# A change to a kernel

A Trainium2 kernel in raw Bass. Each change is traced through the code before it is run; then its result is given, and at the end why.

## The inputs

The reference program's inputs, by name, type and shape:

~~~text
x: float32 [6250, 128]
src: int32 [206250]
dst: int32 [206250]
edge_attr_96: float32 [206250, 96]
L0_gnn_W1l: float32 [128, 128]
L0_gnn_b1l: float32 [128]
L0_gnn_W1r: float32 [128, 128]
L0_gnn_b1r: float32 [128]
L0_gnn_a1: float32 [4, 32]
L0_gnn_c1: float32 [128]
L0_gnn_g1: float32 [128]
L0_gnn_be1: float32 [128]
L0_gnn_W2l: float32 [128, 128]
L0_gnn_b2l: float32 [128]
L0_gnn_W2r: float32 [128, 128]
L0_gnn_b2r: float32 [128]
L0_gnn_a2: float32 [4, 32]
L0_gnn_c2: float32 [128]
L0_gnn_g2: float32 [128]
L0_gnn_be2: float32 [128]
L0_gnn_W3l: float32 [128, 128]
L0_gnn_b3l: float32 [128]
L0_gnn_W3r: float32 [128, 128]
L0_gnn_b3r: float32 [128]
L0_gnn_a3: float32 [1, 128]
L0_gnn_c3: float32 [128]
L0_gnn_g3: float32 [128]
L0_gnn_be3: float32 [128]
L1_gnn_u: float32 [64, 64]
L1_gnn_W1: float32 [288, 256]
L1_gnn_b1: float32 [256]
L1_gnn_gamma: float32 [256]
L1_gnn_beta: float32 [256]
L1_gnn_W2: float32 [256, 128]
L1_gnn_b2: float32 [128]
~~~

## The kernel

This version passes the check below. Parts that the changes do not touch are left out, as marked.

~~~python
import concourse.bass as bass
from concourse import mybir
from contextlib import ExitStack
F32 = mybir.dt.float32
I32 = mybir.dt.int32
BF16 = mybir.dt.bfloat16
ALU = mybir.AluOpType
ACT = mybir.ActivationFunctionType
AX = mybir.AxisListType
P = 128
N_NODES = 6250
N_EDGES = 206250
F = 128
HEADS = 4
D_EDGE = 96
D_GRAPH = 64
HIDDEN = 256
N_GRAPHS = 64
LAYERS = 3
EPS = 1e-5
SLOPE = 0.2
BIG = 1e30
TILES = 26
CHUNK = TILES * P
N_CHUNKS = -(-N_EDGES // CHUNK)
E_PAD = N_CHUNKS * CHUNK
LAST_EDGE = N_EDGES - 1 - (N_CHUNKS - 1) * CHUNK
NO_NODE = 100000
GROUPS = [range(a, min(a + 4, TILES)) for a in range(0, TILES, 4)]
NG = len(GROUPS)
PACE = 8
PAUSES = range(PACE, TILES, PACE)
STEPS = sorted({PACE * b - 1 for b in range(1, len(PAUSES) + 1)} | {g[-1] + 1 for g in GROUPS})
SETS = [range(a, b) for a, b in zip([0] + STEPS[:-1], STEPS)]
SET_OF = [m for m, tiles in enumerate(SETS) for t in tiles]
PAUSE_FOR = {t: [m for m, tiles in enumerate(SETS) if max(t - PACE - 1, 0) <= tiles[-1] < t - 1] for t in PAUSES}
SUMS_AT = {2: (0,), 3: (1, 2), 4: (3, 4), 5: (5, 6)}
EA_CUTS = {3: range(0, 9), 4: range(9, 18), 5: range(18, TILES)}
LH = TILES * HEADS
SQ = 32
LP = SQ * HEADS
NB = 5
NROWS = NB * P
ROUNDS = -(-(N_NODES + P) // NROWS)
N_PAD = ROUNDS * NROWS
EMPTY_BASE = N_PAD - P
LAST_P = (N_NODES - (ROUNDS - 1) * NROWS) // NB
assert LAST_P * NB == N_NODES - (ROUNDS - 1) * NROWS
MAX_ITEMS = N_CHUNKS + N_NODES // P
MAX_ITEMS += MAX_ITEMS % 2
MIN_PAIRS, MAX_PAIRS = N_CHUNKS // 2, MAX_ITEMS // 2
assert N_CHUNKS % 2 == 0
XW = F + HEADS
PARTS = 3
M_ALPHA, M_ONE, M_MAX = F, F + HEADS, F + HEADS + 1
MSG = M_MAX + HEADS
C_ACC, C_DEN, C_CNT, C_EA = HEADS, HEADS + F, 2 * HEADS + F, 2 * HEADS + F + 1
ROW_L = C_CNT
ROW = C_EA + D_EDGE
ITEM_DMAS = 4
XL_FREE = NB * 5 * XW
S_FREE = TILES * P
DIGIT = 128
X_BUFS = 4
BLOCKS = ROUNDS * NB
SETUP_ROW_STEPS = 10
TURN_STEPS = 18
RSQRT_BITS = float(0x5F3759DF)
def gnn_program(nc, x, x_t, edges_t, dst_rows, dst, edge_attr, node_id, Wl, bl, Wr, br, att, c, g, be,
                u, W1, b1, gamma, beta, W2, b2, out):
    ctx = ExitStack()
    with ctx:
        def sb(name, shape, dt=F32):
            return ctx.enter_context(nc.sbuf_tensor(name, shape, dt))
        def sem(name):
            return ctx.enter_context(nc.semaphore(name))
        def sems(name, n):
            return [sem(f"{name}{i}") for i in range(n)]
        def scratch(name, shape, dt=F32):
            return nc.dram_tensor(name, shape, dt, kind="Internal").ap()
        xl_tab = [scratch(f"xl_tab{l}", (N_PAD, XW)) for l in range(LAYERS)]
        xr_tab = [scratch(f"xr_tab{l}", (N_PAD, XW)) for l in range(LAYERS)]
        state = [scratch(f"state{l}", (N_PAD, ROW if l == 0 else ROW_L)) for l in range(LAYERS)]
        item_tab = scratch("item_tab", (MAX_ITEMS, 2), I32)
        digit_tab = scratch("digit_tab", (2, N_CHUNKS, CHUNK), BF16)
# ... lines 86 to 121 left out
        edges = sb("edges", [P, 2, 3, TILES], I32)
        idx, dst_e, dst_next = edges[:, :, 0, :], edges[:, :, 1, :], edges[:, :, 2, :]
        dst_r = sb("dst_r", [LP, 2, P], I32)
        node_row = sb("node_row", [P, 2, P])
        xr_w = sb("xr_w", [P, 2, XW])
        xl_g = sb("xl_g", [P, 2, TILES, XW])
        ea = sb("ea", [P, 2, TILES, D_EDGE])
        st_old = sb("st_old", [P, 2, ROW])
# ... lines 130 to 137 left out
        S = sb("S", [P, 2, TILES, P])
        ST = sb("ST", [P, TILES, P])
# ... lines 140 to 169 left out
        def blocks(flat, at, width=F):
            return flat[:, at:at + NB * width].rearrange("p (j f) -> p j f", j=NB)
        s_flat = S[:, :, :, :].rearrange("p a t n -> p (a t n)")
        xl_flat = xl_g[:, :, :, :].rearrange("p a t f -> p (a t f)")
        ea_flat = ea[:, :, :, :].rearrange("p a t f -> p (a t f)")
        msg_flat = msg[:, :, :].rearrange("p t n -> p (t n)")
# ... lines 176 to 226 left out
        b_lr = s_flat[0:PARTS, F:F + b_all].rearrange("a (l s f) -> a l s f", l=LAYERS, s=2)
        b_rest = s_flat[0:PARTS, F + b_all:F + 2 * b_all]
        def b_rest_of(parts):
            return s_flat[0:parts, F + b_all:F + b_all + LAYERS * F].rearrange("p (l f) -> p l f", l=LAYERS)
        b_cut = s_flat[0:PARTS, F + 2 * b_all:F + 4 * b_all].bitcast(BF16)
        all_dst = xl_flat[0:2 * N_CHUNKS, XL_FREE:XL_FREE + CHUNK // 2].bitcast(I32)
        all_digit = msg_flat[0:2 * N_CHUNKS, 0:CHUNK // 2].bitcast(I32)
        all_digits = [s_flat[0:2 * N_CHUNKS, S_FREE + w * (CHUNK // 4):S_FREE + (w + 1) * (CHUNK // 4)].bitcast(BF16) for w in range(2)]
        bn = sb("bn", [P, 8, 2])
        bn_sum = sb("bn_sum", [P, 2, 4])
        PS = ctx.enter_context(nc.psum_tensor("PS", [P, 8, 512], F32))
        flat = PS[:, :, :].rearrange("p b n -> p (b n)")
        zp = [flat[:, b * 1024:(b + 1) * 1024].rearrange("p (t f) -> p t f", t=4)[:, :, 0:XW] for b in range(2)]
        lt_ps = PS[:, 4, 0:P]
        spread_ps = [PS[:, 6 + b, :] for b in range(2)]
        mb_ps = PS[:, 4, P:P + LP]
        agg_ps = PS[:, 5, 0:MSG]
        t_lr_ps = PS[:, 5, 0:2 * XW]
        t_hT_ps = PS[:, 5, 2 * XW:2 * XW + P]
        ea_ps = PS[:, 5, MSG:MSG + D_EDGE]
        sums_ps = PS[:, 5, 0:MSG + D_EDGE]
        hT_ps = flat[:, 0:NROWS]
        eT_ps = flat[0:D_EDGE, 1024:1024 + NROWS]
        out_ps = [flat[:, q * 1024:q * 1024 + NROWS] for q in range(2)]
        weights_in = sem("weights_in")
        consts_in = sem("consts_in")
        ident_zero = sem("ident_zero")
        ident_made = sem("ident_made")
        ones_made = sem("ones_made")
        lohi_in = sem("lohi_in")
        dst_in = sem("dst_in")
        digits_made = sem("digits_made")
        digits_out = sem("digits_out")
        tab_bc = sem("tab_bc")
        table_made = sem("table_made")
        table_out = sem("table_out")
        table_in = sem("table_in")
        setup = sem("setup")
        rows_made = sem("rows_made")
        idx_loaded = sems("idx_loaded", 2)
        item_loaded = sems("item_loaded", 2)
        ea_loaded = sems("ea_loaded", 2)
        ea_read = sem("ea_read")
        state_loaded = sems("state_loaded", 2)
        state_stored = sem("state_stored")
        gathered = sems("gathered", len(SETS) - 1)
        last_gathered = sems("last_gathered", 2)
        spacer = sem("spacer")
        negdst_done = sem("negdst_done")
        flag_done = sems("flag_done", 5)
        spread = sem("spread")
        spread_read = sem("spread_read")
        onehotT_done = sem("onehotT_done")
        onehot_done = sems("onehot_done", NG)
        expanded = sems("expanded", NG)
        z_done = sems("z_done", NG)
        logit_done = sems("logit_done", NG)
        logitT_done = sem("logitT_done")
        runs_done = sem("runs_done")
        open_done = sem("open_done")
        openmax_done = sem("openmax_done")
        carry_done = sem("carry_done")
        carryT_done = sem("carryT_done")
        up_done = sem("up_done")
        segmax_done = sem("segmax_done")
        segmaxT_done = sem("segmaxT_done")
        shifted_done = sem("shifted_done")
        alpha_done = sem("alpha_done")
        msg_done = sems("msg_done", NG)
        agg_done = sem("agg_done")
        merge_step = sem("merge_step")
        dmax_done = sem("dmax_done")
        rescale_done = sem("rescale_done")
        scaled_done = sem("scaled_done")
        item_done = sem("item_done")
        consts_made = sem("consts_made")
        x_loaded = sems("x_loaded", X_BUFS)
        st_loaded = sems("st_loaded", 2)
        n_stored = sems("n_stored", 2)
        ln_step = sem("ln_step")
        n_mean = sem("n_mean")
        n_sq = sem("n_sq")
        n_var = sem("n_var")
        n_std = sem("n_std")
        n_norm = sem("n_norm")
        n_T = sem("n_T")
        n_Tc = sem("n_Tc")
        n_prod = sem("n_prod")
        n_copied = sem("n_copied")
        n_first = sem("n_first")
        logit_step = sem("logit_step")
        n_made = sem("n_made")
        turn_normed = sem("turn_normed")
        turn_xl = sem("turn_xl")
        turn_rest = sem("turn_rest")
        fx_loaded = sems("fx_loaded", 2)
        h_step = sem("h_step")
        h_mean = sem("h_mean")
# ... lines 325 to 344 left out
        out_made = sem("out_made")
        out_stored = sems("out_stored", 2)
        block = ctx.enter_context(nc.Block())
        NODE_STORES = 3
        WEIGHT_DMAS = 5 * LAYERS + 3
        CONST_DMAS = LAYERS + 2 * LAYERS + 8
        LN_STEPS, LOGIT_STEPS, H_STEPS, X1_STEPS, O_STEPS = 5, 4, 4, 3, 2
        stored_value = 16 * NODE_STORES
        def rounds_of(ap, r):
            return ap[bass.ds(r * NROWS, NROWS), :].rearrange("(p j) f -> p j f", j=NB)
        def over_blocks(ap):
            return ap.unsqueeze(1).to_broadcast([P, NB, ap.shape[1]])
        def over_features(ap, n=F):
            return ap.unsqueeze(2).to_broadcast([P, NB, n])
        def by_tile(ap):
            return ap.rearrange("p (h t) -> p t h", h=HEADS)[:, 0:TILES, :]
        class Chain:
            def __init__(self, eng, step_sem, base=0):
                self.eng, self.sem, self.base, self.n = eng, step_sem, base, 0
            def did(self, instruction):
                instruction.then_inc(self.sem, 1)
                self.n += 1
                return self.n
            def link(self, instruction):
                n = self.did(instruction)
                self.eng.wait_ge(self.sem, self.base + n)
        def rounds(eng, lags, step):
            lag = max(lags)
            def steps(i, n):
                step(*[(2 * i + n - a, (n - a) % 2, i + ((n - a) // 2 + 1)) if n >= a and (lag <= n < lag + 2 or n - a < ROUNDS) else None
                       for a in lags])
            pairs = (ROUNDS - lag) // 2
            for n in range(lag):
                steps(0, n)
            with eng.Fori(0, pairs) as i:
                for n in range(lag, lag + 2):
                    steps(i, n)
            for n in range(lag + 2 * pairs, ROUNDS + lag):
                steps(0, n)
        def pipeline(eng, stage, pairs, last_pair, step):
            def item(i, q):
                return q, pairs * (2 * stage) + 2 * i + (q + 1), pairs * stage + i + 1
            def turned(i, q):
                return item(i, q) if stage < LAYERS - 1 else None
            step(None, None, item(0, 0), None)
            step(item(0, 0), None, item(0, 1), None)
# ... lines 391 to 400 left out
        def _(sp):
            def load_x(r):
                sp.dma_start(x_T[r % X_BUFS], x_t[r]).then_inc(x_loaded[r % X_BUFS], 16)
# ... lines 404 to 442 left out
            for at in (N_PAD - 2 * P, N_PAD - P):
                sp.dma_start(state[LAYERS - 1][at:at + P, :], t_new[:, :]).then_inc(table_out, 16)
                for l in range(1, LAYERS):
                    sp.dma_start(xl_tab[l][at:at + P, :], t_new[:, 0:XW]).then_inc(table_out, 16)
            pairs = sp.value_load(pairs_i[0:1, 1:2], min_val=MIN_PAIRS, max_val=MAX_PAIRS)
            last_pair = sp.value_load(pairs_i[0:1, 2:3], min_val=MIN_PAIRS - 1, max_val=MAX_PAIRS - 1)
            def load_round(at):
                r, q, use = at
                sp.dma_start(n_x[q], rounds_of(x, r)).then_inc(fx_loaded[q], 16)
                sp.dma_start(n_st[q][:, :, 0:ROW_L], rounds_of(state[LAYERS - 1], r)).then_inc(st_loaded[q], 16)
                sp.dma_start(n_st[q][:, :, ROW_L:ROW], rounds_of(state[0], r)[:, :, ROW_L:ROW]).then_inc(st_loaded[q], 16)
            def store_round(r):
                q = r % 2
                sp.wait_ge(n_made, r + 1)
                sp.dma_start(rounds_of(xl_tab[0], r), n_lr[q][:, :, 0, :]).then_inc(n_stored[q], 16)
                sp.dma_start(rounds_of(xr_tab[0], r), n_lr[q][:, :, 1, :]).then_inc(n_stored[q], 16)
                sp.wait_ge(n_first, r + 1)
                sp.dma_start(rounds_of(state[0], r), n_new[:, q, :, :]).then_inc(n_stored[q], 16)
            def load_item(k, q, stage, with_window=True):
                ch = sp.value_load(tab[0:1, bass.ds(2 * k, 1)], min_val=0, max_val=N_CHUNKS - 1)
                base = sp.value_load(tab[0:1, bass.ds(2 * k + 1, 1)], min_val=0, max_val=EMPTY_BASE)
                sp.dma_start(edges[:, q, :, :].rearrange("p w t -> p (w t)"), edges_t[bass.ds(ch, 1), :, :].rearrange("a p n -> (a p) n")).then_inc(idx_loaded[q], 16)
                sp.dma_start(dst_r[:, q, :], dst_rows[bass.ds(ch, 1), :, :].rearrange("a r e -> (a r) e")).then_inc(item_loaded[q], 16)
                sp.dma_start(digits[:, q, :], digit_tab[:, bass.ds(ch, 1), :].rearrange("w a e -> w (a e)")).then_inc(item_loaded[q], 16)
                nodes = node_id[bass.ds(base, P)]
                sp.dma_start(node_row[:, q, :], nodes.rearrange("(a p) -> a p", a=1).to_broadcast([P, P])).then_inc(item_loaded[q], 16)
                if with_window:
                    load_window(base, q, stage)
                return base
            def load_window(base, q, stage):
                sp.dma_start(xr_w[:, q, :], xr_tab[stage][bass.ds(base, P), :]).then_inc(item_loaded[q], 16)
            def chunk(k):
                return sp.value_load(tab[0:1, bass.ds(2 * k, 1)], min_val=0, max_val=N_CHUNKS - 1)
            def load_attributes(ch, q, tiles):
                a, b = tiles[0], tiles[-1] + 1
                sp.dma_start(ea[:, q, a:b, :].rearrange("p t f -> p (t f)"),
                             edge_attr[bass.ds(ch, 1), :, a * D_EDGE:b * D_EDGE].rearrange("a p n -> (a p) n")).then_inc(ea_loaded[q], 16)
            def window(k):
                return sp.value_load(tab[0:1, bass.ds(2 * k + 1, 1)], min_val=0, max_val=EMPTY_BASE)
            def store_turned(k, stage, before):
                base = window(k)
                sp.wait_ge(n_copied, before + k + (BLOCKS + 1))
                sp.dma_start(xl_tab[stage + 1][bass.ds(base, P), :], t_lr[:, 0, :]).then_inc(turn_xl, 16)
                sp.dma_start(xr_tab[stage + 1][bass.ds(base, P), :], t_lr[:, 1, :]).then_inc(turn_rest, 16)
                sp.wait_ge(n_made, before + k + (ROUNDS + 1))
                sp.sem_inc(spacer, 1)
                sp.wait_ge(n_first, before + k + (ROUNDS + 1))
                sp.dma_start(state[stage + 1][bass.ds(base, P), :], t_new[:, :]).then_inc(turn_rest, 16)
            windows = []
            for r in range(ROUNDS):
# ... lines 493 to 495 left out
                if r == 0:
                    sp.wait_ge(table_out, 112)
                    sp.dma_start(tab[:, :], item_tab.rearrange("(a k) w -> a (k w)", a=1)).then_inc(table_in, 16)
                    sp.wait_ge(digits_made, 4)
                    sp.sem_inc(spacer, 1)
                    for w in range(2):
                        sp.dma_start(digit_tab[w].rearrange("c (h e) -> (c h) e", h=2), all_digits[w]).then_inc(digits_out, 16)
                if r == 3:
                    sp.wait_ge(table_in, 16)
                    sp.sem_inc(spacer, 1)
                    sp.wait_ge(digits_out, 32)
                    windows.extend(load_item(q, q, 0, with_window=False) for q in range(2))
            for q in range(2):
                sp.wait_ge(n_stored[q], stored_value * (ROUNDS // 2 + 1))
            for stage in range(LAYERS):
                first, turns = stage == 0, stage < LAYERS - 1
                before = pairs * (2 * stage)
                if not first:
                    sp.wait_ge(turn_rest, before * 32 + 32)
                for q in range(2):
                    load_window(windows[q], q, stage)
                    if first:
                        ch = chunk(q)
                        for tiles in EA_CUTS.values():
                            load_attributes(ch, q, tiles)
                sp.dma_start(st_old[:, 0, 0:ROW if first else ROW_L], state[stage][bass.ds(windows[0], P), :]).then_inc(state_loaded[0], 16)
                def item_step(k, q, behind):
                    here, ahead = window(k), window(k + 1)
                    sp.wait_ge(onehot_done[NG - 1], (before + k + 1) * 2)
                    sp.sem_inc(spacer, 1)
                    sp.wait_ge(logit_done[NG - 1], (before + k + 1) * 3)
                    sp.sem_inc(spacer, 1)
                    load_item(k + 2, q, stage)
                    if turns and behind:
                        store_turned(k - 1, stage, before)
                    if first:
                        ch = chunk(k + 2)
                        for m, tiles in enumerate(EA_CUTS.values()):
                            sp.wait_ge(ea_read, k * len(EA_CUTS) + (m + 1))
                            load_attributes(ch, q, tiles)
                    sp.wait_ge(item_done, before + k + 1)
                    sp.dma_start(state[stage][bass.ds(here, P), :], st_new[:, q, 0:ROW if first else ROW_L]).then_inc(state_stored, 16)
                    sp.wait_ge(state_stored, (before + k + 1) * 16)
                    sp.dma_start(st_old[:, 1 - q, 0:ROW if first else ROW_L], state[stage][bass.ds(ahead, P), :]).then_inc(state_loaded[1 - q], 16)
                item_step(0, 0, False)
                item_step(1, 1, True)
# ... lines 542 to 545 left out
                for q in range(2):
# ... lines 547 to 550 left out
                    if turns:
                        sp.wait_ge(onehot_done[NG - 1], (before + k + 1) * 2)
                        sp.sem_inc(spacer, 1)
                        sp.wait_ge(logit_done[NG - 1], (before + k + 1) * 3)
                        sp.sem_inc(spacer, 1)
                        windows.append(load_item(q, q, stage + 1, with_window=False))
                        store_turned(k - 1, stage, before)
                    sp.wait_ge(item_done, before + k + 1)
                    sp.dma_start(state[stage][bass.ds(here, P), :], st_new[:, q, 0:ROW if first else ROW_L]).then_inc(state_stored, 16)
                    if q == 0:
                        sp.wait_ge(state_stored, (before + k + 1) * 16)
                        sp.dma_start(st_old[:, 1, 0:ROW if first else ROW_L], state[stage][bass.ds(ahead, P), :]).then_inc(state_loaded[1], 16)
                if turns:
                    store_turned(k, stage, before)
                sp.wait_ge(state_stored, (before + k + 1) * 16)
            def last_step(ahead, behind):
                if ahead:
                    if behind:
                        sp.wait_ge(x1_ready, behind[0] + 1)
                    load_round(ahead)
            rounds(sp, (0, 2), last_step)
            def out_step(at):
                r, q, use = at
                sp.wait_ge(out_made, r + 1)
                sp.dma_start(rounds_of(out, r), o_out[q]).then_inc(out_stored[q], 16)
            with sp.Fori(0, ROUNDS // 2 - 1) as i:
                for q in range(2):
                    out_step((2 * i + q, q, i + 1))
            out_step((ROUNDS - 2, 0, ROUNDS // 2))
            sp.wait_ge(out_made, ROUNDS)
            sp.dma_start(out[(ROUNDS - 1) * NROWS:N_NODES, :].rearrange("(p j) f -> p j f", j=NB),
                         o_out[1][0:LAST_P, :, :]).then_inc(out_stored[1], 16)
            for q in range(2):
                sp.wait_ge(out_stored[q], 16 * (ROUNDS // 2 + 1))
        @block.gpsimd
        def _(pool):
            pool.memset(ident[:, :], 0.0).then_inc(ident_zero, 1)
            pool.iota(k_col[:, :], [[0, 1]], base=0, channel_multiplier=1,
                      allow_small_or_imprecise_dtypes=True).then_inc(rows_made, 1)
            pool.wait_ge(ident_zero, 1)
            pool.affine_select(out=ident[:, :], in_=ident[:, :], compare_op=ALU.not_equal, fill=1.0, base=0,
                               pattern=[[-1, P]], channel_multiplier=1).then_inc(ident_made, 1)
            pool.wait_ge(table_made, 1)
            pairs = pool.value_load(pairs_i[0:1, 1:2], min_val=MIN_PAIRS, max_val=MAX_PAIRS)
            for stage in range(LAYERS):
                if stage == 0:
                    for q in range(2):
                        pool.wait_ge(n_stored[q], stored_value * (ROUNDS // 2 + 1))
                else:
                    pool.wait_ge(turn_xl, pairs * (2 * stage * 16) + 16)
                pool.sem_inc(spacer, 1)
                with pool.Fori(0, pairs) as i:
                    for q in range(2):
                        pool.wait_ge(idx_loaded[q], (pairs * stage + i + 1) * 16)
                        v = pairs * (2 * stage) + 2 * i + (q + 1)
                        for t in range(TILES):
                            for m in PAUSE_FOR.get(t, ()):
                                pool.wait_ge(gathered[m], v * (16 * len(SETS[m])))
                                pool.sem_inc(spacer, 1)
                            if t % 4 == 0:
                                pool.wait_ge(msg_done[t // 4], v)
                                pool.sem_inc(spacer, 1)
                            pool.indirect_dma_start(xl_g[:, q, t, :], None, xl_tab[stage][:, :],
                                                    bass.IndirectOffsetOnAxis(idx[:, q, t:t + 1], 0))\
                                .then_inc(last_gathered[q] if SET_OF[t] == len(SETS) - 1 else gathered[SET_OF[t]], 16)
        @block.tensor
        def _(pe):
            for g in range(NG):
                pe.sem_inc(msg_done[g], 2)
            pe.wait_ge(ones_made, 1)
            pe.wait_ge(setup, SETUP_ROW_STEPS)
            pe.matmul(flat[:, 0:2 * N_CHUNKS], ones[0:1, :], tab_row[:, :, :].rearrange("a w c -> a (w c)"),
                      start=True, stop=True).then_inc(tab_bc, 1)
            pe.wait_ge(table_made, 1)
            pairs = pe.value_load(pairs_i[0:1, 1:2], min_val=MIN_PAIRS, max_val=MAX_PAIRS)
            last_pair = pe.value_load(pairs_i[0:1, 2:3], min_val=MIN_PAIRS - 1, max_val=MAX_PAIRS - 1)
            pe.wait_ge(ident_made, 1)
            pe.wait_ge(consts_made, 1)
            for r in range(ROUNDS):
                pe.wait_ge(x_loaded[r % X_BUFS], 16 * (r // X_BUFS + 1))
                for j in range(NB):
                    block = r * NB + j
                    if block >= 8:
                        pe.wait_ge(n_copied, block - 7)
                    pe.matmul(PS[:, block % 8, 0:2 * XW], x_T[r % X_BUFS][:, j * P:(j + 1) * P], w_lr[:, 0, :, :].rearrange("p s f -> p (s f)"),
                              start=True, stop=True).then_inc(n_prod, 1)
            pe.wait_ge(consts_made, 2)
            for stage in range(LAYERS):
                def pe_step(opens, closes, begins, turned):
                    def turn_rows():
                        q, v, use = turned
                        pe.wait_ge(turn_normed, v)
                        pe.transpose(t_hT_ps, t_norm[:, :], ident[:, :]).then_inc(n_T, 1)
                    def turn_products():
                        q, v, use = turned
                        pe.wait_ge(n_Tc, v)
                        pe.matmul(t_lr_ps, ones_h[:, :], b_parts[:, stage + 1, :, :].rearrange("a s f -> a (s f)"), start=True, stop=False)
                        pe.matmul(t_lr_ps, t_hT[:, :], w_lr[:, stage + 1, :, :].rearrange("p s f -> p (s f)"), start=False, stop=True)\
                            .then_inc(n_prod, 1)
                    def spread_group(item, g):
                        q, v, use = item
                        if g == 0:
                            pe.wait_ge(negdst_done, v)
                        elif g > 1:
                            pe.wait_ge(spread_read, v * NG - NG + g - 1)
                        a, n = GROUPS[g][0] * P, len(GROUPS[g]) * P
                        pe.matmul(spread_ps[(q + g) % 2][:, 0:n], digit_w[:, :], digits[:, q, a:a + n], start=True, stop=True).then_inc(spread, 1)
                    def expand(g):
                        q, v, use = opens
                        if g == 0:
                            pe.wait_ge(item_loaded[q], use * (16 * ITEM_DMAS))
                        pe.wait_ge(onehotT_done, v * NG - NG + g + 1)
                        if g >= 2:
                            pe.wait_ge(z_done[g - 2], v)
                        for n, t in enumerate(GROUPS[g]):
                            last = pe.matmul(zp[(q + g) % 2][:, n, :], ST[:, t, :], xr_w[:, q, :], start=True, stop=True)
                        last.then_inc(expanded[g], 1)
                    def close(part):
                        q, v, use = closes
                        if part == "rows":
                            pe.wait_ge(logit_done[NG - 1], v * 3)
                            pe.transpose(lt_ps, logit[:, q, :], ident[:, :]).then_inc(logitT_done, 1)
                        if part == "max":
                            pe.wait_ge(segmax_done, v)
                            pe.transpose(mb_ps, seg_max[:, :], ident[:, :]).then_inc(segmaxT_done, 1)
                    def attribute_sums(tiles):
                        q, v, use = closes
                        if tiles[0] == 0:
                            pe.matmul(sums_ps, ones[:, :], zeros[:, :], start=True, stop=False)
                            pe.wait_ge(ea_loaded[q], use * (16 * len(EA_CUTS)))
                            pe.wait_ge(onehot_done[NG - 1], v * 2)
                            pe.wait_ge(runs_done, v)
                        for t in tiles:
                            last = pe.matmul(ea_ps, S[:, q, t, :], ea[:, q, t, :], start=False, stop=False)
                        last.then_inc(ea_read, 1)
                    def sums(g):
                        q, v, use = closes
                        pe.wait_ge(onehot_done[g], v * 2)
                        pe.wait_ge(msg_done[g], v + 2)
                        for t in GROUPS[g]:
                            last = pe.matmul(agg_ps, S[:, q, t, :], msg[:, t, :], start=t == 0 and stage > 0, stop=t == TILES - 1)
                        if g == NG - 1:
                            last.then_inc(agg_done, 1)
                    if closes:
                        close("rows")
                    for g in range(NG):
                        if opens and g == 0:
                            expand(0)
# ... lines 699 to 708 left out
                        elif opens:
                            expand(g)
                            if g + 2 < NG:
                                spread_group(opens, g + 2)
                        if closes and g == 2:
                            close("max")
                        if turned and closes and g == 3:
                            pe.wait_ge(n_copied, turned[1] + BLOCKS)
                        if closes and stage == 0 and g in EA_CUTS:
                            attribute_sums(EA_CUTS[g])
                        if closes:
                            for m in SUMS_AT.get(g - 1, ()):
                                sums(m)
                    if begins:
                        spread_group(begins, 0)
                        spread_group(begins, 1)
                pipeline(pe, stage, pairs, last_pair, pe_step)
            pe.wait_ge(consts_in, 16 * CONST_DMAS)
            for h in range(2):
# ... lines 728 to 766 left out
            def squares_of(y, c):
                for j in range(NB):
                    last = act.activation(n_junk[:, j, :], y[:, j, :], ACT.Square, bias=c[:, 1, j:j + 1], accum_out=c[:, 2, j:j + 1])
                return last
# ... lines 771 to 779 left out
                    def turn_hidden():
                        q, v, use = turned
                        act.wait_ge(n_T, v)
                        act.activation(t_hT[:, :], t_hT_ps, ACT.Relu, bias=be_col[:, stage:stage + 1], scale=g_col[:, stage:stage + 1]).then_inc(n_Tc, 1)
                    def turn_copies():
                        q, v, use = turned
                        act.wait_ge(n_prod, v + BLOCKS)
                        act.wait_ge(turn_xl, v * 16)
                        act.sem_inc(spacer, 1)
                        act.wait_ge(turn_rest, v * 32)
                        act.copy(t_lr[:, :, :].rearrange("p s f -> p (s f)"), t_lr_ps).then_inc(n_copied, 1)
                        act.wait_ge(n_copied, v + BLOCKS)
                        act.copy(t_new[:, C_ACC:C_ACC + F], t_lr[:, 0, 0:F]).then_inc(n_first, 1)
                    def onehot(g):
                        q, v, use = opens
                        n = len(GROUPS[g])
                        if g == 0:
                            act.wait_ge(item_loaded[q], use * (16 * ITEM_DMAS))
                            act.wait_ge(negdst_done, v)
                        for m, t in enumerate(GROUPS[g]):
                            last = act.activation(dist[:, (q + g) % 2, m, :], node_row[:, q, :], ACT.Abs, bias=neg_dst[:, q, t:t + 1])
                        last.then_inc(onehot_done[g], 1)
                        act.wait_ge(onehot_done[g], v * 2 - 1)
                        act.activation(S[:, q, GROUPS[g][0]:GROUPS[g][0] + n, :], dist[:, (q + g) % 2, 0:n, :], ACT.Relu, bias=1.0, scale=-1.0)\
                            .then_inc(onehot_done[g], 1)
                    def penalties():
                        act.wait_ge(flag_done[0], opens[1])
                        act.activation(row_pen[:, 1:P], row_eq[:, 1:P], ACT.Identity, bias=neg_big[:, :], scale=BIG)
                        act.wait_ge(flag_done[3], opens[1])
                        for d in range(2):
                            act.activation(enter_pen[:, d, :], tile_eq[:, d:d + TILES], ACT.Identity, bias=neg_big[:, :], scale=BIG)
                        act.activation(through_pen[:, :, :], through[:, :, :], ACT.Identity, bias=neg_big[:, :], scale=BIG).then_inc(flag_done[4], 1)
                    def onehotT(item, g):
                        q, v, use = item
                        done = v * NG - NG + g + 1
                        n = len(GROUPS[g]) * P
                        act.wait_ge(spread, done)
                        if g >= 2:
                            act.wait_ge(onehotT_done, done - 2)
                        act.activation(distT[:, (q + g) % 2, 0:n], spread_ps[(q + g) % 2][:, 0:n], ACT.Abs, bias=neg_node[:, q:q + 1]).then_inc(spread_read, 1)
                        act.wait_ge(spread_read, done)
                        act.activation(ST[:, GROUPS[g][0]:GROUPS[g][-1] + 1, :].rearrange("p t n -> p (t n)"), distT[:, (q + g) % 2, 0:n], ACT.Relu,
                                       bias=1.0, scale=-1.0).then_inc(onehotT_done, 1)
# ... lines 823 to 916 left out
        def _(dve):
# ... lines 918 to 959 left out
            dve.wait_ge(table_made, 1)
            pairs = dve.value_load(pairs_i[0:1, 1:2], min_val=MIN_PAIRS, max_val=MAX_PAIRS)
            last_pair = dve.value_load(pairs_i[0:1, 2:3], min_val=MIN_PAIRS - 1, max_val=MAX_PAIRS - 1)
            dve.wait_ge(ident_made, 1)
# ... lines 964 to 985 left out
            def mean_of(n, y, c, mean_sem):
                n.link(dve.reduce_sum(c[:, 0, :], y, axis=AX.X))
                dve.tensor_scalar(c[:, 1, :], c[:, 0, :], -1.0 / F, None, ALU.mult).then_inc(mean_sem, 1)
            def variance_of(c, sq_sem, v, var_sem):
                dve.wait_ge(sq_sem, v)
                dve.tensor_scalar(c[:, 3, :], c[:, 2, :], 1.0 / F, EPS, ALU.mult, ALU.add).then_inc(var_sem, 1)
            def normalized(n, to, y, c, std_sem, v):
                dve.wait_ge(std_sem, v)
                n.link(dve.reciprocal(c[:, 5, :], c[:, 4, :]))
                for j in range(NB):
                    last = dve.tensor_scalar(to(j), y[:, j, :], c[:, 1, j:j + 1], c[:, 5, j:j + 1], ALU.add, ALU.mult)
                return last
            def layer_mean(l, at):
                r, q, use = at
                n = Chain(dve, ln_step, r * LN_STEPS)
                dve.wait_ge(st_loaded[q], use * 32)
                n.link(dve.reciprocal(n_rd[:, :, :], n_st[q][:, :, C_DEN:C_DEN + HEADS]))
                n.link(dve.tensor_tensor(out=n_y.rearrange("p j (h f) -> p j h f", h=HEADS),
                                         in0=n_st[q][:, :, C_ACC:C_ACC + F].rearrange("p j (h f) -> p j h f", h=HEADS),
                                         in1=n_rd[:, :, :].unsqueeze(3).to_broadcast([P, NB, HEADS, F // HEADS]), op=ALU.mult))
                n.link(dve.tensor_tensor(out=n_y, in0=n_y, in1=over_blocks(c_b[:, l, :]), op=ALU.add))
                mean_of(n, n_y, n_c, n_mean)
                return n
            def layer_norm(n, l, at):
                r, q, use = at
                v = r + 1
                variance_of(n_c, n_sq, v, n_var)
                normalized(n, lambda j: n_in[q][:, j, :], n_y, n_c, n_std, v).then_inc(n_norm, 1)
                assert n.n == LN_STEPS, n.n
            def node_logits(stage, at):
                r, q, use = at
                n = Chain(dve, logit_step, r * LOGIT_STEPS)
                dve.wait_ge(n_stored[q], use * stored_value)
                dve.sem_inc(spacer, 1)
                for j in range(NB):
                    dve.wait_ge(n_prod, r * NB + j + 1)
                    dve.tensor_tensor(out=n_lr[q][:, j, :, :].rearrange("p s f -> p (s f)"), in0=PS[:, (r * NB + j) % 8, 0:2 * XW],
                                      in1=b_row[:, :, :].rearrange("p s f -> p (s f)"), op=ALU.add).then_inc(n_copied, 1)
                dve.wait_ge(n_copied, (r + 1) * NB)
                lr = n_lr[q]
                n.link(dve.tensor_tensor(out=n_sum, in0=lr[:, :, 0, 0:F], in1=lr[:, :, 1, 0:F], op=ALU.add))
                n.link(dve.scalar_tensor_tensor(n_relu, n_sum, 0.0, over_blocks(att_relu[:, stage, :]), ALU.max, ALU.mult))
                if stage < LAYERS - 1:
                    n.link(dve.reduce_sum(n_rs[:, :, :], n_relu.rearrange("p j (h f) -> p j h f", h=HEADS), axis=AX.X))
                    relu_part = n_rs[:, :, :]
                else:
                    n.link(dve.reduce_sum(n_rs[:, :, 0], n_relu, axis=AX.X))
                    relu_part = over_features(n_rs[:, :, 0], HEADS)
                n.link(dve.tensor_tensor(out=n_m[:, :, :], in0=relu_part, in1=lr[:, :, 0, F:XW], op=ALU.add))
                dve.tensor_tensor(out=n_new[:, q, :, 0:HEADS], in0=n_m[:, :, :], in1=lr[:, :, 1, F:XW], op=ALU.add).then_inc(n_made, 1)
                assert n.n == LOGIT_STEPS, n.n
            def edge_step(stage, opens, closes, begins, turned):
                def prepare():
                    q, v, use = begins
                    dve.wait_ge(item_loaded[q], use * (16 * ITEM_DMAS))
                    dve.sem_inc(spacer, 1)
                    dve.wait_ge(idx_loaded[q], use * 16)
                    dve.tensor_tensor(out=neg_node[:, q:q + 1], in0=neg_p[:, :], in1=node_row[:, q, 0:1], op=ALU.subtract)
                    dve.tensor_scalar(neg_dst[:, q, :], dst_e[:, q, :], -1.0, None, ALU.mult).then_inc(negdst_done, 1)
                def add_transforms(g):
                    q, v, use = opens
                    a, n = GROUPS[g][0], len(GROUPS[g])
                    dve.wait_ge(expanded[g], v)
                    if g < NG - 1:
                        for m in sorted({SET_OF[t] for t in GROUPS[g]}):
                            dve.wait_ge(gathered[m], v * (16 * len(SETS[m])))
                            dve.sem_inc(spacer, 1)
                    else:
                        dve.wait_ge(last_gathered[q], use * (16 * n))
                    dve.tensor_tensor(out=z[:, (q + g) % 2, 0:n, :], in0=zp[(q + g) % 2][:, 0:n, :], in1=xl_g[:, q, a:a + n, :],
                                      op=ALU.add).then_inc(z_done[g], 1)
                def relu_att(g):
                    q, v, use = opens
                    n = len(GROUPS[g])
                    dve.wait_ge(z_done[g], v)
                    dve.scalar_tensor_tensor(am[:, (q + g) % 2, 0:n, :], z[:, (q + g) % 2, 0:n, 0:F], 0.0,
                                             att_relu[:, stage, :].unsqueeze(1).to_broadcast([P, n, F]), ALU.max, ALU.mult)\
                        .then_inc(logit_done[g], 1)
                def sum_heads(g):
                    q, v, use = opens
                    a, n = GROUPS[g][0], len(GROUPS[g])
                    dve.wait_ge(logit_done[g], v * 3 - 2)
                    if stage < LAYERS - 1:
                        s = dve.reduce_sum(relu_logit[:, a * HEADS:(a + n) * HEADS],
                                           am[:, (q + g) % 2, 0:n, :].rearrange("p t (h f) -> p (t h) f", h=HEADS), axis=AX.X)
                    else:
                        s = dve.reduce_sum(relu_logit[:, a:a + n], am[:, (q + g) % 2, 0:n, :], axis=AX.X)
                    s.then_inc(logit_done[g], 1)
                def add_linear(g):
                    q, v, use = opens
                    a, n = GROUPS[g][0], len(GROUPS[g])
                    dve.wait_ge(logit_done[g], v * 3 - 1)
                    if stage < LAYERS - 1:
                        part = relu_logit[:, a * HEADS:(a + n) * HEADS].rearrange("p (t h) -> p t h", h=HEADS)
                    else:
                        part = relu_logit[:, a:a + n].unsqueeze(2).to_broadcast([P, n, HEADS])
                    dve.tensor_tensor(out=by_tile(logit[:, q, :])[:, a:a + n, :], in0=part, in1=z[:, (q + g) % 2, 0:n, F:XW],
                                      op=ALU.add).then_inc(logit_done[g], 1)
                def flags():
                    q, v, use = opens
                    dve.tensor_tensor(out=row_eq[:, 1:P], in0=dst_r[:, q, 1:P], in1=dst_r[:, q, 0:P - 1], op=ALU.is_equal).then_inc(flag_done[0], 1)
                    dve.tensor_tensor(out=seg_last[:, :], in0=dst_e[:, q, :], in1=dst_next[:, q, :], op=ALU.not_equal).then_inc(flag_done[1], 1)
                    dve.tensor_copy(ends[:, :, :], dst_r[:, q, 0:P:P - 1].unsqueeze(2).to_broadcast([P, 2, SQ])).then_inc(flag_done[2], 1)
                    dve.wait_ge(flag_done[2], v * 3 - 2)
                    dve.transpose(ends_T[:, :, :].rearrange("p a t -> p (a t)"), ends[:, :, :].rearrange("p a t -> p (a t)")).then_inc(flag_done[2], 1)
                    dve.wait_ge(flag_done[2], v * 3 - 1)
                    dve.tensor_tensor(out=tile_eq[:, 1:TILES], in0=ends_T[:, 0, 1:TILES], in1=ends_T[:, 1, 0:TILES - 1], op=ALU.is_equal)
                    dve.tensor_tensor(out=tile_one[:, :], in0=ends_T[:, 0, 0:TILES], in1=ends_T[:, 1, 0:TILES], op=ALU.is_equal).then_inc(flag_done[2], 1)
                    dve.wait_ge(flag_done[1], v)
                    dve.tensor_scalar(seg_last[:, TILES - 1:TILES], seg_last[:, TILES - 1:TILES], ident[:, P - 1:P], None, ALU.max)
                    dve.wait_ge(flag_done[2], v * 3)
                    for d in range(2):
                        w = dve.tensor_tensor(out=through[:, d, :], in0=tile_eq[:, d:d + TILES], in1=tile_one[:, :], op=ALU.mult)
                    w.then_inc(flag_done[3], 1)
                def runs():
                    q, v, use = closes
                    dve.wait_ge(logitT_done, v)
                    dve.wait_ge(flag_done[4], v)
                    dve.tensor_tensor_scan(run_up[:, :], row_pen[:, 0:P], lt_ps, -BIG, ALU.add, ALU.max)
                    dve.tensor_tensor_scan(run_down[:, ::-1], row_pen[:, 1:P + 1][:, ::-1], lt_ps[:, ::-1], -BIG, ALU.add, ALU.max)\
                        .then_inc(runs_done, 1)
                def carries():
# ... lines 1108 to 1111 left out
                    dve.wait_ge(open_done, v)
                    dve.tensor_tensor_scan(open_max[:, 0, 1:TILES + 1], through_pen[:, 0, :], run_T[:, 0, 0:TILES], -BIG, ALU.add, ALU.max)
                    dve.tensor_tensor_scan(open_max[:, 1, 1:TILES + 1][:, ::-1], through_pen[:, 1, :][:, ::-1], run_T[:, 1, 0:TILES][:, ::-1], -BIG,
                                           ALU.add, ALU.max).then_inc(openmax_done, 1)
                    dve.wait_ge(openmax_done, v)
                    dve.tensor_tensor(out=carry[:, 0, 0:TILES], in0=open_max[:, 0, 0:TILES], in1=enter_pen[:, 0, :], op=ALU.add)
# ... lines 1118 to 1120 left out
                def maxima():
                    q, v, use = closes
                    dve.wait_ge(carryT_done, v)
                    dve.tensor_tensor_scan(up[:, :], row_pen[:, 0:P], lt_ps, carry_T[:, 0, SQ - 1:SQ], ALU.add, ALU.max).then_inc(up_done, 1)
                    dve.wait_ge(up_done, v)
                    dve.tensor_tensor_scan(seg_max[:, ::-1], row_pen[:, 1:P + 1][:, ::-1], up[:, ::-1], carry_T[:, 1, 0:1], ALU.add, ALU.max)\
                        .then_inc(segmax_done, 1)
                def shift():
                    q, v, use = closes
                    dve.wait_ge(segmaxT_done, v)
                    dve.tensor_tensor(out=shifted[:, :].rearrange("p (t h) -> p t h", h=HEADS), in0=by_tile(logit[:, q, :]),
                                      in1=by_tile(mb_ps), op=ALU.subtract).then_inc(shifted_done, 1)
                    dve.tensor_tensor(out=msg[:, :, M_MAX:MSG], in0=by_tile(mb_ps),
                                      in1=seg_last[:, :].unsqueeze(2).to_broadcast([P, TILES, HEADS]), op=ALU.mult)
                def message(g):
                    q, v, use = closes
                    a, n = GROUPS[g][0], len(GROUPS[g])
                    if g == 0:
                        dve.wait_ge(alpha_done, v)
                    dve.tensor_tensor(out=msg[:, a:a + n, 0:F].rearrange("p t (h f) -> p t h f", h=HEADS),
                                      in0=xl_g[:, q, a:a + n, 0:F].rearrange("p t (h f) -> p t h f", h=HEADS),
                                      in1=msg[:, a:a + n, M_ALPHA:M_ONE].unsqueeze(3).to_broadcast([P, n, HEADS, F // HEADS]),
                                      op=ALU.mult).then_inc(msg_done[g], 1)
                def new_max():
                    q, v, use = closes
# ... lines 1146 to 1152 left out
                    dve.wait_ge(state_loaded[q], use * 16)
                    dve.tensor_tensor(out=st_new[:, q, 0:HEADS], in0=chunk_max[:, :], in1=st_old[:, q, 0:HEADS], op=ALU.max).then_inc(merge_step, 1)
                    dve.wait_ge(merge_step, v * 4)
                    dve.tensor_tensor(out=dmax[:, 0, :], in0=st_old[:, q, 0:HEADS], in1=st_new[:, q, 0:HEADS], op=ALU.subtract)
                    dve.tensor_tensor(out=dmax[:, 1, :], in0=chunk_max[:, :], in1=st_new[:, q, 0:HEADS], op=ALU.subtract).then_inc(dmax_done, 1)
                def new_state():
                    q, v, use = closes
                    dve.wait_ge(rescale_done, v)
                    for w, (row, f) in enumerate(((st_old[:, q, C_ACC:C_CNT], rescale[:, 0, :]), (agg_ps[:, 0:F + HEADS], rescale[:, 1, :]))):
                        dve.tensor_tensor(out=scaled[:, w, 0:F].rearrange("p (h f) -> p h f", h=HEADS),
                                          in0=row[:, 0:F].rearrange("p (h f) -> p h f", h=HEADS),
# ... lines 1164 to 1171 left out
                def turn_norm():
# ... lines 1173 to 1179 left out
                    n.link(dve.tensor_tensor(out=t_y[:, :], in0=t_y[:, :], in1=c_b[:, stage, :], op=ALU.add))
                    dve.sem_inc(spacer, 1)
                    n.link(dve.bn_stats(t_bn[:, :], t_y[:, :]))
                    dve.sem_inc(spacer, 1)
# ... lines 1184 to 1265 left out
            def hidden_mean(at):
                r, q, use = at
                n = Chain(dve, h_step, r * H_STEPS)
                dve.wait_ge(n_norm, r + 1)
                n.link(dve.tensor_tensor(out=n_in[q], in0=n_in[q], in1=over_blocks(g_b[:, :]), op=ALU.mult))
                n.link(dve.tensor_tensor(out=n_in[q], in0=n_in[q], in1=over_blocks(be_b[:, :]), op=ALU.add))
                dve.wait_ge(fx_loaded[q], use * 16)
                n.link(dve.scalar_tensor_tensor(n_h, n_in[q], 0.0, n_x[q], ALU.max, ALU.add))
                mean_of(n, n_h, h_c, h_mean)
                assert n.n == H_STEPS, n.n
            def x1_and_attributes(at):
                r, q, use = at
                n = Chain(dve, x1_step, r * X1_STEPS)
                variance_of(h_c, h_sq, r + 1, h_var)
                n.link(dve.tensor_scalar(n_cnt[:, 0, :], n_st[q][:, :, C_CNT], 1.0, None, ALU.max))
                n.link(dve.reciprocal(n_cnt[:, 1, :], n_cnt[:, 0, :]))
                dve.tensor_tensor(out=n_e[:, :, :], in0=n_st[q][:, :, C_EA:ROW], in1=over_features(n_cnt[:, 1, :], D_EDGE), op=ALU.mult)
                normalized(n, lambda j: n_in[q][:, j, :], n_h, h_c, h_std, r + 1)\
                    .then_inc(x1_ready, 1)
                assert n.n == X1_STEPS, n.n
            def last_step(ahead, behind):
                if ahead:
                    n = layer_mean(LAYERS - 1, ahead)
                if behind:
                    x1_and_attributes(behind)
                if ahead:
                    layer_norm(n, LAYERS - 1, ahead)
                    hidden_mean(ahead)
# ... lines 1294 to 1328 left out
_LAYER = {"Wl": "W{}l", "bl": "b{}l", "Wr": "W{}r", "br": "b{}r", "att": "a{}", "c": "c{}", "g": "g{}", "be": "be{}"}
_LAST = ("u", "W1", "b1", "gamma", "beta", "W2", "b2")
def kernel(**inputs):
# ... lines 1332 to 1336 left out
    def given(name, a):
        arrays[name] = np.ascontiguousarray(a)
        return nc.dram_tensor(name, a.shape, mybir.dt.from_np(a.dtype), kind="ExternalInput").ap()
    def padded(a, rows, value):
        a = np.asarray(a)
        return np.concatenate([a, np.full((rows - a.shape[0],) + a.shape[1:], value, a.dtype)])
    def by_partition(flat):
        return flat.reshape((N_CHUNKS, TILES, P) + flat.shape[1:]).swapaxes(1, 2)
    dst = padded(inputs["dst"], E_PAD + 1, NO_NODE)
    args = {
# ... lines 1347 to 1350 left out
        "dst_rows": given("dst_rows", np.tile(np.pad(dst[0:E_PAD].reshape(N_CHUNKS, TILES, P), ((0, 0), (0, SQ - TILES), (0, 0))), (1, HEADS, 1))),
# ... lines 1352 to 1359 left out
    args["out"] = nc.dram_tensor("out", (N_NODES, F), F32, kind="ExternalOutput").ap()
# ... lines 1361 to 1364 left out
~~~

## The check

Each version is built for the chip and then run in the instruction-level simulator with its race detector on. The run must end, and the outputs must be finite and agree with the reference within bounds. A version can fail by a data race, a semaphore race, a deadlock, NaN or inf, wrong values, a read of memory that it has not written, or a refusal by the build. The simulator fills memory that was never written with NaN and refuses most reads of bytes that still belong to an earlier tile.

## Change 1, to the kernel above

~~~diff
--- before.py
+++ after.py
@@ -28,7 +28,7 @@
 NO_NODE = 100000
 GROUPS = [range(a, min(a + 4, TILES)) for a in range(0, TILES, 4)]
 NG = len(GROUPS)
-PACE = 8
+PACE = TILES
 PAUSES = range(PACE, TILES, PACE)
 STEPS = sorted({PACE * b - 1 for b in range(1, len(PAUSES) + 1)} | {g[-1] + 1 for g in GROUPS})
 SETS = [range(a, b) for a, b in zip([0] + STEPS[:-1], STEPS)]
~~~

### Trace

1. The diff has one hunk: `PACE` goes from 8 to `TILES` = 26. It feeds `PAUSES`, `STEPS`, `SETS`, `SET_OF` and `PAUSE_FOR`, and through them the number of `gathered` semaphores, the Pool's waits, and the waits in `add_transforms`. No buffer, shape or bank changes.

2. Derived values before the change: `PAUSES` = 8, 16, 24 and `STEPS` = 4, 7, 8, 12, 15, 16, 20, 23, 24, 26. That gives ten sets and nine `gathered` semaphores. `PAUSE_FOR` is {8: [0, 1], 16: [2, 3, 4], 24: [5, 6, 7]}.
After the change, `range(26, 26, 26)` is empty and `STEPS` = 4, 8, 12, 16, 20, 24, 26. There are seven sets, one per group, and six `gathered` semaphores. `PAUSE_FOR` is {}.

3. Do the counts still agree? Tile 0 has `SET_OF` 0 and tile 23 has 5. Tiles 24 and 25 have 6 = `len(SETS) - 1`, so they increment `last_gathered[q]`. `add_transforms(0)` waits for `gathered[0]` at `v * 64`, supplied by four gathers of 16 per item. The middle group 3 waits for `gathered[3]` at `v * 64`. Group 6 waits for `last_gathered[q]` at `use * 32`, two gathers per item. Every target is reachable and no index exceeds six semaphores, so neither a missing name nor a starved wait arises here.

4. Does the removed pause protect the bytes of `xl_g`? Item v writes slot q, and `pool.wait_ge(msg_done[t // 4], v)` remains. The PE starts each `msg_done` at 2, so v = 3 needs the message of item 1, the previous user of slot 0. Items 1 and 2 use different slots. Slot reuse is closed by that wait. The index reads are still behind `idx_loaded[q]`.

5. Does anything order gathers of consecutive items on one semaphore? For Pool item v = 1, t = 0..3, `msg_done[0] >= 1` holds from the start, and four gathers increment `gathered[0]` toward 64. The remaining tiles pass through `msg_done[1..6] >= 1`, also true at once. For v = 2, `idx_loaded[1] >= 16` concerns a load by the SP, and `msg_done[0] >= 2` is true from the initial increment. Four more gathers can then be issued on `gathered[0]`. No remaining Pool wait observes completion of an item 1 gather.

6. The consumer of item 1 is `dve.wait_ge(gathered[0], 64)`. Item 2's gathers can be outstanding together with item 1's. The Trainium skill's DMA page says each of the 16 engines posts its own increment, and that two DMAs in flight on one semaphore can fill the count before the earlier data has landed. Issue on one Pool queue is not completion order. Thus 64 can be composed partly of item 2's increments while a tile 0..3 row of item 1 is still missing.

7. Did the old code close this? At t = 8 of item 1 the Pool waited for `gathered[0]` and `gathered[1]`, so tiles 0..6 had landed before item 2 began. At 16 and 24 it did the same for tiles 7..14 and 15..22. Tile 23, on the old `gathered[8]`, was left without a direct wait. Its next use came 26 gathers later, after item 2's own pauses at 8 and 16. Those pauses observe other gathers, so they are no strict proof under the engine rules; that this version passes suggests the detector credits some queue order. This lowers confidence, but it does not supply the wait now missing for sets 0 to 5.

8. Later items: for v = 3, `msg_done[0] >= 3` means item 1's message 0. That follows `close("max")` at g == 2, which follows the PE's `expand(2)` and its wait for `z_done[0]` of item 2, hence item 2's `gathered[0]` wait. Group 0 closes from v = 3 onward. For groups 1 to 5 the ordering depends on the DVE step order, which is left out. The open window proven by printed lines is items 1 and 2.

9. Could the descriptor queue overflow instead? Up to 52 gathers of 128 rows can be outstanding. The skill names an overflow of the Pool carveout as a cause of hangs, but gives no exact admission rule for these gathers. At an even spread, 52 gathers give about 8 × 52 = 416 data descriptors per engine, so no certain hang follows. Removing `sem_inc(spacer, 1)` affects no printed wait.

10. Weighing: values and slot protection remain plausible, and a hang by descriptors is only possible. The first fault expected is the semaphore race on `gathered[0]`, where item 1's wait and item 2's increments are unordered. The main doubt is whether the detector credits queue order among these gathers, as step 7 suggests for tile 23.

Verdict before the run: it fails with a semaphore race (chance of passing: 36 in 100).

### Result

The version failed with a semaphore race.

~~~text
SemaphoreRace: Pool (I-2598) increments semaphore 125:gathered0 from 64 to 80 and is not ordered after DVE (I-8803)'s wait for it >= 64, which can be met by Pool (I-2503) (incremented it to 16), Pool (I-2506) (incremented it to 32), Pool (I-2509) (incremented it to 48), Pool (I-2512) (incremented it to 64) and also by Pool (I-2506) (incremented it to 32), Pool (I-2509) (incremented it to 48), Pool (I-2512) (incremented it to 64) and this update: on hardware the wait may pass after either.
~~~

## Trying a fix

Steps 5 and 6 found this. On `gathered0` DVE's `>= 64` counts item 1's four gathers; Pool's 64 to 80 is item 2's first, ordered after neither, because `PACE = TILES` empties `PAUSE_FOR`. Each shared set needs its previous item's full count observed before reuse, without new semaphores.

~~~diff
--- before.py
+++ after.py
@@ -610,4 +610,7 @@
                             if t % 4 == 0:
                                 pool.wait_ge(msg_done[t // 4], v)
+                                pool.sem_inc(spacer, 1)
+                            if SET_OF[t] < len(SETS) - 1 and t == SETS[SET_OF[t]][0]:
+                                pool.wait_ge(gathered[SET_OF[t]], v * (16 * len(SETS[SET_OF[t]])) - 16 * len(SETS[SET_OF[t]]))
                                 pool.sem_inc(spacer, 1)
                             pool.indirect_dma_start(xl_g[:, q, t, :], None, xl_tab[stage][:, :],
~~~

Before item 2 touches `gathered[0]`, Pool now observes 64, so the increment to 80 follows every increment that DVE's wait counted. Sets 1 to 5 get the same order, and `last_gathered` already alternates by `q`. Item 1 waits for 0, and later targets need only earlier gathers, so no cycle arises. Within an item no pause returns. The remaining risk is the larger number of outstanding gathers, or a second fault that the pauses had covered. Chance of passing: 87 in 100.

The patched version passed the check.

The run confirms that the wait on the previous item's count orders all six shared sets (no chip was used). The patch cures the fault. It gives up the overlap of one set's gathers across two items. "Within an item no pause returns" holds only for waits on the item's own gathers: Pool can also stall at tiles 4, 8, 12, 16 and 20 on the previous item's gathers. "Needs" is too strong even without new semaphores: an increment ordered after DVE's own wait is safe too. With new ones, a semaphore per slot, as `last_gathered` has, is another way.

## Why change 1 failed

The deciding rule is in the Trainium skill's DMA page: the engines that carry a DMA finish independently, so two DMAs in flight on one semaphore can fill its count early. Before the change, the pause at tile 8 observed the current item's counts on `gathered[0]` and `gathered[1]`, and the pauses at 16 and 24 those on `gathered[2]` to `gathered[7]`. A chip could read stale rows of `xl_g` in the failing version (not run).

The trace in hindsight. The forecast was right, and steps 5 and 6 decided it.

Step 7 is false in "they are no strict proof under the engine rules". By the DMA page, all 16 engines post for a DMA from the Pool queue, and each increment lands only after every earlier write of that engine. Item 2's full count at its pause at tile 8 therefore covers item 1's tile 23. "The detector credits some queue order" was a guess that fits the earlier pass.

Step 8 is false in "Group 0 closes from `v = 3` onward". Each stage's pipeline opens its first item with `step(item(0, 0), None, item(0, 1), None)`, which closes nothing. For the second item of a later stage, `msg_done[0] >= v` is met by the message of the previous stage's last item, which does not follow DVE's wait for the new stage's first item. The window on `gathered[0]` therefore opens again there, and the patch's wait closes it too.

Step 8 left groups 1 to 5 of later items open because of left-out lines. The patched version orders sets 0 to 5 on Pool itself, whatever those lines hold. Step 9's depth of 52 gathers is not reached in the patched version: each shared set first waits for the previous item's gathers of that set, which keeps the number outstanding well below 52.

To carry over. When waits between DMAs that share a semaphore are removed, check that each later increment is still ordered after the earlier wait on that semaphore or after the increments which that wait counted. Initial credits such as `pe.sem_inc(msg_done[g], 2)` can let the remaining waits pass without giving that order.
